# A change to a kernel

A Trainium2 kernel in raw Bass. Each change is traced through the code before it is run; then its result is given, and at the end why.

## The inputs

From the reference program:

~~~python
kernel_name = 'mk_sandwich_d2_jaxref_r8_4a3301'
~~~

The reference program's inputs, by name, type and shape:

~~~text
L0_attn_x: float32 [2, 1024, 128]
L0_attn_Wq: float32 [512, 128]
L0_attn_Wk: float32 [512, 128]
L0_attn_Wv: float32 [1024, 128]
L0_ffn_gate_w: float32 [8, 128]
L0_ffn_w1: float32 [8, 128, 128]
L0_ffn_b1: float32 [8, 128]
L0_ffn_w2: float32 [8, 128, 128]
L0_ffn_b2: float32 [8, 128]
L0_ffn_w3: float32 [8, 128, 128]
L0_ffn_b3: float32 [8, 128]
L0_ffn_sw1: float32 [256, 128]
L0_ffn_sw2: float32 [256, 128]
L0_ffn_sw3: float32 [128, 256]
L1_attn_Wq: float32 [128, 128]
L1_attn_bq: float32 [128]
L1_attn_Wk: float32 [128, 128]
L1_attn_bk: float32 [128]
L1_attn_Wv: float32 [128, 128]
L1_attn_bv: float32 [128]
L1_attn_Wo: float32 [128, 128]
L1_attn_bo: float32 [128]
L1_ffn_wqkv: float32 [2, 128, 1536]
L1_ffn_q_scale: float32 [2, 64]
L1_ffn_k_scale: float32 [2, 64]
L1_ffn_wo: float32 [2, 512, 128]
L1_ffn_ln_g: float32 [2, 128]
L1_ffn_ln_b: float32 [2, 128]
L1_ffn_w1: float32 [2, 128, 682]
L1_ffn_b1: float32 [2, 682]
L1_ffn_w2: float32 [2, 341, 128]
L1_ffn_b2: float32 [2, 128]
~~~

## The kernel

This version passes the check below. Parts that the changes do not touch are left out, as marked.

~~~python
from contextlib import ExitStack
import concourse.bass as bass
from concourse import mybir
F32 = mybir.dt.float32
BF16 = mybir.dt.bfloat16
U32 = mybir.dt.uint32
ALU = mybir.AluOpType
ACT = mybir.ActivationFunctionType
AX_X = mybir.AxisListType.X
P = 128
D = 128
BATCH, SEQ = 2, 1024
TOK = BATCH * SEQ
TILES = TOK // P
QT = SEQ // P
CH = 512
NCH = TOK // CH
# ... lines 18 to 23 left out
GROUPS = H1 // 4
STRIP = 32
DEPTH, H2, HD2, WIN = 2, 8, 64, 64
INNER = H2 * HD2
QK = 8.0
HID = int(D * 4 * 2 / 3)
ARENA = 15360
NPB = 4
class Chain:
    def __init__(self, eng, sem, base=0):
        self.eng, self.sem, self.base, self.n = eng, sem, base, 0
    def link(self, ins):
        ins.then_inc(self.sem, 1)
        self.n += 1
    def settle(self):
        self.eng.wait_ge(self.sem, self.base + self.n)
    def step(self, ins):
        self.link(ins)
        self.settle()
def build(nc, a, out, UNTIL=4):
    with ExitStack() as ctx:
        def sb(name, shape, dt=F32):
            return ctx.enter_context(nc.sbuf_tensor(name, shape, dt))
        def sem(name):
            return ctx.enter_context(nc.semaphore(name))
        x_sb = sb("x_sb", [P, TILES, D])
        xn = sb("xn", [P, TILES, D])
# ... lines 51 to 54 left out
        mv = sb("mv", [P, TILES, 2])
        sd = sb("sd", [P, TILES])
        rstd = sb("rstd", [P, TILES])
        eps_c = sb("eps_c", [P, 1])
        ps = ctx.enter_context(nc.psum_tensor("ps", [P, 8, CH], F32))
# ... lines 60 to 62 left out
        probs = sb("probs", [P, NPB, SEQ])
# ... lines 64 to 75 left out
        def carve(at, *shape):
            n = 1
            for x in shape:
                n *= x
            v = arena[:, at:at + n]
            if len(shape) > 1:
                names = "abcd"[:len(shape)]
                v = v.rearrange(f"p ({' '.join(names)}) -> p {' '.join(names)}",
                                **{c: x for c, x in zip(names[1:], shape[1:])})
            return v, at + n
        fnat, at = carve(0, 30, P)
        gnat = sb("gnat", [STRIP, P])
        fT, at = carve(at, E0 + 1, 3, P)
        swT, at = carve(at, 6, P)
        gateT = sb("gateT", [P, E0])
        work2 = sb("work2", [P, DEPTH * 3 * INNER])
        fb = sb("fb", [P, E0 + 1, 3])
        sel_f, at = carve(at, E0, 2, P)
        sel_f = sel_f[0:STRIP]
        sel, at = carve(at, (E0 + 1) * P)
# ... lines 96 to 124 left out
        c_sb, at = carve(0, 2, SEQ)
        c_T, at = carve(at, 4, SEQ)
        c_part = arena[:, ARENA - 6 * SEQ:ARENA].bitcast(BF16).rearrange("p (w b n c) -> p w b n c", w=2, b=2, n=3)
        oT1, at = carve(at, GROUPS + 1, SEQ)
        oT0, at = carve(at, GROUPS, SEQ)
# ... lines 130 to 134 left out
        SUB = P // WIN
# ... lines 136 to 141 left out
        rot_c, at = carve(0, TILES, 2, HD2)
        rot_s, at = carve(at, TILES, 2, HD2)
        base_c, at = carve(at, QT, 2, HD2)
        base_s, at = carve(at, QT, 2, HD2)
        mask_f, at = carve(at, 2, P)
        hT, at = carve(at, WIN + TOK)
        l_qkv, at = carve(at, 3 * INNER)
        l_o, at = carve(at, 4, P)
        l_up, at = carve(at, 2 * HID)
        l_down, at = carve(at, 3, P)
        w4up, at = carve(at, DEPTH, 2 * HID)
# ... lines 153 to 159 stand in the diff
        d_nm = sb("d_nm", [P, 2, H2])
        d_nm8 = sb("d_nm8", [P, 2, H2])
        d_sum = sb("d_sum", [P, 2, H2])
# ... lines 163 to 171 left out
        d_pT = pf[:, 2048:3072].rearrange("p (h c) -> p h c", h=H2)
        d_kT = pf[:, 3072:4096].rearrange("p (n m c) -> p n m c", n=2, m=4)
        d_qT = pf[:, 4096:4608].rearrange("p (m c) -> p m c", m=4)
        d_o = pf[:, 4608:5632].rearrange("p (n m c) -> p n m c", n=2, m=4)
        d_va = pf[:, 5632:6656].rearrange("p (n c) -> p n c", n=2)
        d_vs = pf[:, 6656:7680].rearrange("p (n c) -> p n c", n=2)
# ... lines 178 to 185 left out
        s_sd = sem("s_sd")
        s_xn = sem("s_xn")
        s_xTp = sem("s_xTp")
        s_xT = sem("s_xT")
        s_yp = sem("s_yp")
        s_dve = sem("s_dve")
        s_res = sem("s_res")
        s_y = [sem(f"s_y{n}") for n in range(4)]
        s_w0p = sem("s_w0p")
        s_w0t = sem("s_w0t")
        s_a_wst = sem("s_a_wst")
        s_a_projq = sem("s_a_projq")
# ... lines 198 to 283 left out
        s_d_m = sem("s_d_m")
        s_d_sq = sem("s_d_sq")
# ... lines 286 to 288 left out
        s_d_add = sem("s_d_add")
        s_d_kq = sem("s_d_kq")
        s_d_qkt = sem("s_d_qkt")
# ... lines 292 to 297 stand in the diff
        s_d_e = sem("s_d_e")
        s_d_rr = sem("s_d_rr")
        s_d_p = sem("s_d_p")
        s_d_pt = sem("s_d_pt")
        s_d_pT = sem("s_d_pT")
        s_d_o = sem("s_d_o")
        s_d_oT = sem("s_d_oT")
        s_d_w = sem("s_d_w")
        s_d_z = sem("s_d_z")
        s_d_chain = sem("s_d_chain")
        s_f_hT = sem("s_f_hT")
# ... lines 309 to 326 left out
        def _(sp):
            for b in range(BATCH):
                sp.dma_start(x_sb[:, b * QT:(b + 1) * QT, :],
# ... lines 330 to 359 left out
            def c_stack(g, b):
                for j in range(4):
                    head = bass.ds((4 * g + j) * HD1, HD1)
# ... lines 363 to 376 left out
            with sp.Fori(0, GROUPS - 1) as g:
                for b in range(BATCH):
                    sp.wait_ge(s_c_scores, 8 * QT * g + 4 * QT * (b + 1))
                    sp.sem_inc(s_c_go, 1)
                    c_stack(g + 1, b)
            sp.wait_ge(s_c_scores, 2 * CU * (GROUPS - 1) + 1)
            sp.sem_inc(s_c_st[0], STACK)
# ... lines 384 to 388 left out
            for l in range(DEPTH):
# ... lines 390 to 393 left out
                                     a["L1_ffn_b1"][l, HID * part + r:HID * part + r + n]
                                     .rearrange("(d o) -> d o", o=1)).then_inc(s_ld_d, 16)
                for m, w in enumerate(("L1_ffn_b2", "L1_ffn_ln_g", "L1_ffn_ln_b")):
                    sp.dma_start(b4[:, l, 6 + m:7 + m], a[w][l].rearrange("(d o) -> d o", o=1)).then_inc(s_ld_d, 16)
                for m, w in enumerate(("L1_ffn_q_scale", "L1_ffn_k_scale")):
                    sp.dma_start(qk_scale[:, l, m, :], a[w][l].partition_broadcast(P)).then_inc(s_ld_d, 16)
            sp.wait_ge(s_res, UNTIL)
            for b in range(BATCH):
                sp.dma_start(out[b].rearrange("(t p) d -> p t d", p=P),
                             x_sb[:, b * QT:(b + 1) * QT, :]).then_inc(s_out, 16)
            sp.wait_ge(s_out, 16 * BATCH)
        NU = 16
        def exists(t, shift):
            return not isinstance(t, int) or 0 <= t + shift < TILES
# ... lines 408 to 416 left out
        def _(pe):
            def norm_in(k):
                for g in range(NCH):
                    pe.wait_ge(s_xn, NCH * k + g + 1)
                    for i in range(4):
                        ins = pe.transpose(ps[:, g, i * P:(i + 1) * P], xn[:, 4 * g + i, :], ident[:, :])
                    ins.then_inc(s_xTp, 1)
            def norm_out(k, src=yT):
                for g in range(NCH):
                    for i in range(4):
                        t = 4 * g + i
                        ins = pe.transpose(ps[:, g, i * P:(i + 1) * P], src[:, t * P:(t + 1) * P], ident[:, :])
                    ins.then_inc(s_yp, 1)
# ... lines 430 to 473 left out
            with pe.Fori(0, PAIRS) as p:
                for b in range(BATCH):
                    n0 = 2 * NU * p + NU * b
                    m = 2 * p + b
                    def scores(u):
# ... lines 479 to 483 left out
                        elif u == 1:
# ... lines 485 to 536 left out
            norm_out(0)
# ... lines 538 to 610 left out
            norm_out(1)
# ... lines 612 to 749 left out
            norm_out(2)
            norm_in(3)
            pe.wait_ge(s_d_init, 1)
            with pe.Fori(0, DEPTH) as l:
                T0 = TILES * l
                def proj_qk(t, par):
                    n = T0 + t
                    pe.wait_ge(s_d_hq, n + 1)
                    if exists(t, -1):
                        pe.wait_ge(s_d_m, n)
                        pe.wait_ge(s_d_sq, n)
                    for i in range(2):
                        ins = pe.matmul(ps[:, i, :], hq[:, par, :], l_qkv[:, i * INNER:(i + 1) * INNER],
                                        start=True, stop=True)
# ... lines 764 to 769 stand in the diff
                            pe.wait_ge(s_d_pT, n - 1)
                        for i in range(2 * 4):
# ... lines 772 to 788 stand in the diff
                    if exists(t, -1):
                        pe.wait_ge(s_d_p, n)
                        for h in range(H2):
                            ins = pe.transpose(ps[:, 4 + h // 4, (h % 4) * P:(h % 4 + 1) * P],
                                               d_p[:, 1 - par, h, :], ident[:, :])
                        ins.then_inc(s_d_pt, 1)
                    if exists(t, 0):
                        if exists(t, -1):
                            pe.wait_ge(s_d_e, n)
                        for i in range(2):
                            pe.matmul(ps[:, 6 + i, :].rearrange("p (h c) -> p h c", c=P), ident_b[:, :],
                                      mask_b[:, bass.ds(t, 1), :].to_broadcast([P, 4, P]),
                                      start=True, stop=False, skip_group_check=True)
# ... lines 802 to 810 stand in the diff
                        ins.then_inc(s_d_s, 1)
                    if exists(t, -2):
                        pe.wait_ge(s_d_oT, n - 1)
# ... lines 814 to 829 stand in the diff
                            for i, v in enumerate((d_vs, d_va)):
                                ins = pe.matmul(ps[r:r + HD2, 2, m * P + i * WIN:m * P + (i + 1) * WIN],
                                                v[:, 1 - par, h * HD2:(h + 1) * HD2],
                                                d_pT[:, 4 * (h % 2) + m, i * WIN:(i + 1) * WIN], start=True, stop=True,
                                                skip_group_check=True)
                        ins.then_inc(s_d_o, 1)
                pe.wait_ge(s_d_wst, l + 1)
                proj_qk(0, 0)
                proj_qk(1, 1)
                walk(pe, step, TILES + 2)
                pe.wait_ge(s_f_hT, l + 1)
                for g in range(NCH):
                    for i in range(4):
                        t = 4 * g + i
                        ins = pe.transpose(ps[:, g, i * P:(i + 1) * P], hT[:, WIN + t * P:WIN + (t + 1) * P],
                                           ident[:, :])
                    ins.then_inc(s_f_hp, 1)
                for g in range(NCH):
                    pe.wait_ge(s_f_xn, NCH * l + g + 1)
                    for i in range(4):
                        ins = pe.transpose(ps[:, 4 + g, i * P:(i + 1) * P], xn[:, 4 * g + i, :], ident[:, :])
# ... lines 851 to 875 left out
            norm_out(3, xT)
        @block.vector
        def _(dve):
            ch = Chain(dve, s_dve)
            def normalise_stats(n, src):
                for t in range(TILES):
                    ch.link(dve.bn_stats(stats[:, t, :], src(t)))
                ch.settle()
                for t in range(TILES):
                    ins = dve.bn_aggr(mv[:, t, :], stats[:, t, :])
                ins.then_inc(s_var, 1)
                dve.wait_ge(s_sd, n)
                ch.step(dve.reciprocal(rstd[:, :], sd[:, :]))
            def norm_in(k):
                normalise_stats(2 * k + 1, lambda t: x_sb[:, t, :])
                for t in range(TILES):
                    ins = dve.tensor_scalar(xn[:, t, :], x_sb[:, t, :], mv[:, t, 0:1], rstd[:, t:t + 1],
                                            ALU.subtract, ALU.mult)
                    if t % 4 == 3:
                        ins.then_inc(s_xn, 1)
            def norm_out(k):
                def tile(t):
                    if t % 4 == 0:
                        dve.wait_ge(s_yp, NCH * k + t // 4 + 1)
                    return ps[:, t // 4, (t % 4) * P:(t % 4 + 1) * P]
                normalise_stats(2 * k + 2, tile)
                for t in range(TILES):
                    ch.link(dve.tensor_scalar(xn[:, t, :], ps[:, t // 4, (t % 4) * P:(t % 4 + 1) * P],
                                              mv[:, t, 0:1], rstd[:, t:t + 1], ALU.subtract, ALU.mult))
                ch.settle()
                dve.tensor_tensor(x_sb[:, :, :], x_sb[:, :, :], xn[:, :, :], ALU.add).then_inc(s_res, 1)
                dve.wait_ge(s_res, k + 1)
            dve.memset(w3o[:, :, :], 0.0)
            dve.memset(b4[:, :, :], 0.0).then_inc(s_ld_z, 1)
            dve.sem_inc(s_c_evB, 1)
            dve.memset(eps_c[:, :], EPS).then_inc(s_eps, 1)
            dve.sem_inc(s_a_evB, 1)
            dve.sem_inc(s_a_oadd, 1)
            dve.wait_ge(s_ld_x, 16 * BATCH)
            norm_in(0)
            for g, dst in enumerate((w0q[:, 0:4, :], w0k[:, 0:4, :], w0v[:, 0:2, :], w0v[:, 2:4, :])):
                dve.wait_ge(s_w0p, g + 1)
                ch.link(dve.tensor_copy(dst, ps[:, 4 + g, :].rearrange("p (n c) -> p n c", n=dst.shape[1])))
            ch.settle()
# ... lines 920 to 922 left out
            for g in range(9):
# ... lines 924 to 929 left out
                elif g < 8:
# ... lines 931 to 953 left out
            with dve.Fori(0, PAIRS) as p:
                for b in range(BATCH):
# ... lines 956 to 962 left out
                    def rrecip(u):
# ... lines 964 to 966 left out
                        dve.tensor_scalar(probs[:, u % NPB, :], probs[:, u % NPB, :], rrow[:, u:u + 1], None,
                                          ALU.mult).then_inc(s_a_norm, 1)
# ... lines 969 to 973 left out
                    def add_out(qc):
# ... lines 975 to 977 left out
                        dve.tensor_tensor(y, ps[:, 6 + qc, :], y, ALU.add).then_inc(s_a_oadd, 1)
# ... lines 979 to 992 left out
            dve.sem_inc(s_y[0], 1)
            norm_out(0)
# ... lines 995 to 999 left out
            ch.step(dve.tensor_reduce(gmax[:, :], lg, AX_X, ALU.max))
            dve.tensor_tensor(gw[:, 0], lg, per_token(gmax[:, :]), ALU.subtract).then_inc(s_gshift, 1)
            dve.wait_ge(s_gexp, 1)
            ch.step(dve.tensor_reduce(gsum[:, :], gw[:, 1], AX_X, ALU.add))
            ch.step(dve.reciprocal(gmax[:, :], gsum[:, :]))
            ch.step(dve.tensor_tensor(gw[:, 2], gw[:, 1], per_token(gmax[:, :]), ALU.mult))
            for t in range(TILES):
                ch.link(dve.max(gw[:, 3, t, :], gw[:, 2, t, :]))
            ch.settle()
            for t in range(TILES):
                ch.link(dve.max_index(top_i[:, t, :], gw[:, 3, t, :], gw[:, 2, t, :]))
            ch.settle()
            ch.step(dve.tensor_copy(gw[:, 4], top_i[:, :, :]))
            for r in range(2):
                ch.link(dve.tensor_tensor(gw[:, 5 + r], iota8[:, :, :], per_token(gw[:, 4, :, r]), ALU.is_equal))
            ch.settle()
            ch.step(dve.tensor_tensor(G[:, :, 24:32], gw[:, 5], gw[:, 6], ALU.add))
            gb = e_sg[:, 0, 0:3 * TILES * E0 // 2].bitcast(BF16).rearrange("p (n t e) -> p n t e", t=TILES, e=E0)
            rest = gw[:, 2]
            for r in range(3):
                ch.step(dve.tensor_copy(gb[:, r], rest))
                ch.step(dve.tensor_copy(G[:, :, 8 * r:8 * r + 8], gb[:, r]))
                if r < 2:
                    ch.step(dve.tensor_tensor(gw[:, 5 + r], rest, gb[:, r], ALU.subtract))
                    rest = gw[:, 5 + r]
            dve.sem_inc(s_G, 1)
            for k in range(2 * NCH):
                dve.wait_ge(s_sh_u, k + 1)
                dve.wait_ge(s_sh_silu, k + 1)
                dve.tensor_tensor(e_sh[:, k % 2, :], ps[:, 2 + k % 2, :], e_sg[:, k % 2, :], ALU.mult)\
# ... lines 1030 to 1035 left out
            with dve.Fori(0, E0 // 2) as i:
                n0 = 2 * NCH * i
                def scale(k):
# ... lines 1039 to 1042 left out
                    dve.tensor_tensor(e_xs[:, k % 2, :], ps[:, k % 2, :], xT[:, c * CH:(c + 1) * CH], ALU.mult)\
                       .then_inc(s_e_xs, 1)
                scale(0)
                for k in range(2 * NCH):
# ... lines 1047 to 1051 left out
                    dve.scalar_tensor_tensor(out=e_t3[:, k % 2, :], in0=ps[:, 5 + k % 2, :], scalar=e_b[:, s, 2:3],
                                             in1=e_mask[:, k % 2, :], op0=ALU.add, op1=ALU.mult)\
# ... lines 1054 to 1057 left out
                    dve.scalar_tensor_tensor(out=e_t[:, k % 2, :], in0=ps[:, 7, :], scalar=e_b[:, s, 1:2],
                                             in1=e_t3[:, k % 2, :], op0=ALU.add, op1=ALU.mult)\
# ... lines 1060 to 1064 left out
            norm_out(1)
            norm_in(2)
            dve.wait_ge(s_c_bp, 1)
            dve.tensor_tensor(bias_y[:, :], ps[:, 4, 0:1], b3o[:, :], ALU.add).then_inc(s_c_by, 1)
            def c_table(g, j):
                dve.tensor_scalar(c_T[:, j, :], rel[:, :], slopes[:, bass.ds(4 * g + j, 1)], None, ALU.mult)\
# ... lines 1071 to 1074 left out
            def c_divide(f, b, g, half):
# ... lines 1076 to 1079 left out
                dve.tensor_tensor(o, ps[:, 5, :], c_o[:, n], ALU.mult).then_inc(s_c_oT, 1)
            for b in range(BATCH):
                q = probs[:, 2 * b, :]
                dve.wait_ge(s_c_proj, 2 * b + 1)
                dve.tensor_scalar(q.rearrange("p (n c) -> p n c", n=2), ps[:, 4 * b:4 * b + 2, :], b3n[:, 0:1],
                                  HD1 ** -0.5, ALU.add, ALU.mult).then_inc(s_c_qe, 1)
                dve.wait_ge(s_c_qe, b + 1)
                ch.step(dve.tensor_copy(c_part[:, 0, b, 0, :], q))
                ch.step(dve.tensor_tensor(q, q, c_part[:, 0, b, 0, :], ALU.subtract))
                ch.step(dve.tensor_copy(c_part[:, 0, b, 1, :], q))
                dve.tensor_tensor(c_part[:, 0, b, 2, :], q, c_part[:, 0, b, 1, :], ALU.subtract).then_inc(s_c_pq, 1)
# ... lines 1091 to 1094 left out
            ch.step(dve.memset(rowsum[:, :], 1.0))
            def c_bias(n0, u):
# ... lines 1097 to 1101 left out
                dve.sem_inc(s_c_go, 1)
                s2 = ps[:, 2 * (u % 2):2 * (u % 2) + 2, :].rearrange("p n c -> p (n c)")[:, 0:w]
                dve.tensor_tensor_reduce(c_sb[:, u % 2, 0:w], s2, c_T[:, j, SEQ - w:SEQ], 1.0, -3.0e38,
                                         ALU.add, ALU.max, cmax[:, u:u + 1]).then_inc(s_c_bias, 1)
                dve.wait_ge(s_c_bias, n0 + u + 1)
                dve.tensor_scalar(negmax[:, u:u + 1], cmax[:, u:u + 1], -1.0, None, ALU.mult)\
# ... lines 1108 to 1146 left out
            c_divide(2 * GROUPS, 0, GROUPS, 1)
            norm_out(2)
            norm_in(3)
# ... lines 1150 to 1155 stand in the diff
            ch.settle()
            for b in range(BATCH):
                ch.link(dve.tensor_copy(mask_b[:, b * QT, :], mask_f[:, 0, :]))
# ... lines 1159 to 1164 stand in the diff
                T0 = TILES * l
                lch = Chain(dve, s_d_chain, PER_LAYER * l)
                def shift():
                    lch.link(dve.tensor_copy(hT[0:64, WIN:WIN + TOK], xT[0:64, :]))
                    for b in range(BATCH):
                        lch.link(dve.tensor_copy(hT[64:P, WIN + b * SEQ + 1:WIN + (b + 1) * SEQ],
                                                 xT[64:P, b * SEQ:(b + 1) * SEQ - 1]))
                    lch.settle()
                lch.link(dve.tensor_copy(l_qkv, w4qkv[:, l, :]))
                lch.link(dve.tensor_copy(l_up, w4up[:, l, :]))
                lch.link(dve.tensor_copy(l_o, w4o[:, l, :, :]))
                lch.link(dve.tensor_copy(l_b[:, :], b4[:, l, :]))
                for m, (r, n) in enumerate(M1):
                    lch.link(dve.tensor_copy(l_down[0:n, m, :], w4down[0:n, l, m, :]))
                sc = qk_scale[:, l, :, :]
                for b in range(BATCH):
                    t0 = b * QT
                    for n in range(2):
                        lch.link(dve.tensor_tensor(rot_c[:, t0:t0 + QT, n, :], base_c[:, :, n, :],
                                                   sc[:, n:n + 1, :].to_broadcast([P, QT, HD2]), ALU.mult))
                        for half in range(2):
                            d, e = 32 * half, 32 * (1 - half)
                            lch.link(dve.tensor_tensor(rot_s[:, t0:t0 + QT, n, d:d + 32], base_s[:, :, n, d:d + 32],
                                                       sc[:, n:n + 1, e:e + 32].to_broadcast([P, QT, 32]), ALU.mult))
                shift()
                dve.sem_inc(s_d_wst, 1)
                def copy_hq(t, par):
                    if exists(t, -2):
                        dve.wait_ge(s_d_qkp, T0 + t - 1)
                    dve.tensor_scalar(hq[:, par, :], hT[:, bass.ds(WIN + t * P, P)], 0.0, None, ALU.add)\
                       .then_inc(s_d_hq, 1)
# ... lines 1196 to 1202 stand in the diff
                    qk = ps[:, 0:2, :].rearrange("p n (h d) -> p n h d", d=HD2)
                    mA = d_mA[:, par, :].rearrange("p (n h d) -> p n h d", n=2, d=HD2)
                    mB = d_mB[:, par, :].rearrange("p (n h d) -> p n h d", n=2, d=HD2)
                    def heads(v):
                        return v.rearrange("p t n d -> p n t d").to_broadcast([P, 2, H2, v.shape[3]])
                    dve.wait_ge(s_d_sq, n + 1)
                    dve.tensor_tensor(mA, qk, heads(rot_c[:, bass.ds(t, 1), :, :]), ALU.mult)
                    for d, e in ((0, 32), (32, 0)):
                        ins = dve.tensor_tensor(mB[:, :, :, d:d + 32], qk[:, :, :, e:e + 32],
                                                heads(rot_s[:, bass.ds(t, 1), :, d:d + 32]), ALU.mult)
                    ins.then_inc(s_d_m, 1)
                    dve.tensor_reduce(ss[:, par, :], d_sq[:, par, :].rearrange("p (h d) -> p h d", d=HD2),
                                      AX_X, ALU.add).then_inc(s_d_ss, 1)
                    dve.wait_ge(s_d_ss, n + 1)
# ... lines 1217 to 1222 stand in the diff
                        dve.wait_ge(s_d_pt, n)
                        dve.tensor_copy(d_pT[:, :, :].rearrange("p h c -> p (h c)"),
                                        ps[:, 4:6, :].rearrange("p n c -> p (n c)")).then_inc(s_d_pT, 1)
                    if exists(t, 0):
                        dve.wait_ge(s_d_s, n + 1)
                        dve.tensor_reduce(d_nm[:, par, :], ps[:, 6:8, :].rearrange("p n (h c) -> p (n h) c", c=P),
                                          AX_X, ALU.max).then_inc(s_d_nm, 1)
                        dve.wait_ge(s_d_nm, n + 1)
                        dve.tensor_scalar(d_nm8[:, par, :], d_nm[:, par, :], -QK, None, ALU.mult)\
                           .then_inc(s_d_nm8, 1)
                    if exists(t, -2):
                        dve.wait_ge(s_d_w, n - 1)
                        z = xT[:, bass.ds((t - 2) * P, P)]
                        dve.tensor_tensor(z, ps[:, 3, 0:P], z, ALU.add).then_inc(s_d_z, 1)
                    if exists(t, 3):
                        copy_hq(t + 3, 1 - par)
                    if exists(t, 1):
                        copy_hv(t + 1, 1 - par)
                    if exists(t, 0):
                        dve.wait_ge(s_d_e, n + 1)
                        dve.reciprocal(d_rr[:, par, :], d_sum[:, par, :]).then_inc(s_d_rr, 1)
                copy_hq(0, 0)
                copy_hq(1, 1)
                rotate(0, 0)
                copy_hq(2, 0)
# ... lines 1248 to 1254 stand in the diff
                    if t % 4 == 0:
                        dve.wait_ge(s_f_hp, NCH * l + t // 4 + 1)
                    lch.link(dve.bn_stats(stats[:, t, :], ps[:, t // 4, (t % 4) * P:(t % 4 + 1) * P]))
                lch.settle()
                dve.sem_inc(s_f_go, 1)
                for t in range(TILES):
                    ins = dve.bn_aggr(mv[:, t, :], stats[:, t, :])
                ins.then_inc(s_f_var, 1)
                dve.wait_ge(s_f_sd, l + 1)
                lch.step(dve.reciprocal(rstd[:, :], sd[:, :]))
                for t in range(TILES):
                    ins = dve.tensor_scalar(xn[:, t, :], ps[:, t // 4, (t % 4) * P:(t % 4 + 1) * P],
                                            mv[:, t, 0:1], rstd[:, t:t + 1], ALU.subtract, ALU.mult)
                    if t % 4 == 3:
                        ins.then_inc(s_f_xn, 1)
                def add_down(c):
                    dve.wait_ge(s_f_y, NCH * l + c + 1)
                    z = xT[:, c * CH:(c + 1) * CH]
                    dve.scalar_tensor_tensor(out=z, in0=ps[:, 6 + c % 2, :], scalar=l_b[:, 6:7], in1=z,
                                             op0=ALU.add, op1=ALU.add).then_inc(s_f_z, 1)
                for c in range(NCH):
                    for m, (r, n) in enumerate(M1):
# ... lines 1277 to 1279 left out
                        dve.scalar_tensor_tensor(out=gbuf[0:n, c % 2, m, :], in0=ps[0:n, 3 + m, :],
                                                 scalar=l_b[0:n, m:m + 1], in1=gbuf[0:n, c % 2, m, :],
                                                 op0=ALU.add, op1=ALU.mult).then_inc(s_f_u, 1)
# ... lines 1283 to 1287 left out
            norm_out(3)
        @block.scalar
        def _(act):
            def norm_in(k):
                act.wait_ge(s_var, 2 * k + 1)
                act.activation(sd[:, :], mv[:, :, 1], ACT.Sqrt, bias=eps_c[:, 0:1]).then_inc(s_sd, 1)
                for g in range(NCH):
                    act.wait_ge(s_xTp, NCH * k + g + 1)
                    act.copy(xT[:, g * CH:(g + 1) * CH], ps[:, g, :]).then_inc(s_xT, 1)
            def norm_out(k):
                act.wait_ge(s_var, 2 * k + 2)
                act.activation(sd[:, :], mv[:, :, 1], ACT.Sqrt, bias=eps_c[:, 0:1]).then_inc(s_sd, 1)
            act.sem_inc(s_a_evA, 1)
            act.wait_ge(s_eps, 1)
            norm_in(0)
            def a_evac_q(m):
                act.wait_ge(s_a_projq, m)
                act.copy(q_st[:, :].rearrange("p (n c) -> p n c", n=2), ps[:, 0:2, :]).then_inc(s_a_q, 1)
            def a_evac_v(m):
                act.wait_ge(s_a_projv0, m)
                act.copy(v_st[:, 0:4, :].rearrange("p (n k) c -> p n (k c)", n=2), ps[:, 0:2, :]).then_inc(s_a_v0, 1)
# ... lines 1309 to 1311 left out
            with act.Fori(0, PAIRS) as p:
                for b in range(BATCH):
# ... lines 1314 to 1322 left out
                    def copy_out(u):
                        act.wait_ge(s_a_trans, 2 * (n0 + u) + 1)
                        c, q = u // 4, (u % 4) * P
                        act.copy(probsT[:, c % 2, 0:4, q:q + P],
# ... lines 1327 to 1335 left out
            norm_out(0)
# ... lines 1337 to 1339 left out
            for k in range(2 * NCH):
# ... lines 1341 to 1346 left out
                if k >= 3 and k % 2 == 1:
                    c = k // 2 - 1
                    act.wait_ge(s_sh_z, c + 1)
                    act.copy(yT[:, c * CH:(c + 1) * CH], ps[:, 4 + c % 2, :]).then_inc(s_sh_y, 1)
            act.wait_ge(s_sh_z, NCH)
            act.copy(yT[:, (NCH - 1) * CH:NCH * CH], ps[:, 4 + (NCH - 1) % 2, :]).then_inc(s_sh_y, 1)
            for g in range(NCH):
                act.wait_ge(s_gTp, g + 1)
                act.copy(gT[:, g * CH:(g + 1) * CH], ps[0:STRIP, 6 + g % 2, :]).then_inc(s_gT, 1)
            with act.Fori(0, E0 // 2) as i:
                n0 = 2 * NCH * i
                def mask(k):
# ... lines 1359 to 1361 left out
                    act.copy(e_mask[:, k % 2, :], ps[:, 2, :]).then_inc(s_e_mask, 1)
# ... lines 1363 to 1369 left out
            norm_out(1)
            norm_in(2)
            act.sem_inc(s_c_evA, 1)
            act.sem_inc(s_c_o, 1)
            def c_key(b, part):
# ... lines 1375 to 1382 left out
                act.copy(c_part[:, 1, b, part, :], k).then_inc(s_c_ke, 1)
            def c_keep_sums(f):
                act.wait_ge(s_c_rrp, f + 1)
                act.copy(c_rT[:, :], ps[0:STRIP, 5, 0:P]).then_inc(s_c_rT, 1)
# ... lines 1387 to 1390 left out
            act.copy(v_nat[:, :, :].rearrange("p (n k) c -> p n (k c)", n=4), ps[:, 0:4, :]).then_inc(s_c_v, 1)
# ... lines 1392 to 1404 left out
            def c_out(m, qt):
# ... lines 1406 to 1408 left out
                act.copy(c_o[:, qt * P:(qt + 1) * P], ps[:, 6 + qt % 2, 0:P]).then_inc(s_c_o, 1)
            def c_out_last(m):
                act.wait_ge(s_c_pv, QT * m + 1)
                act.copy(c_o[:, (QT - 1) * P:QT * P], ps[:, 7, 0:P]).then_inc(s_c_o, 1)
            c_soft(0, 0, 0, 0)
            c_soft(0, 0, 0, 1)
            with act.Fori(0, GROUPS) as g:
                for b in range(BATCH):
# ... lines 1417 to 1419 left out
                    def copy_out(u):
# ... lines 1421 to 1423 left out
                        act.copy(c_pT[:, qt % 2, j, 0:k, :],
# ... lines 1425 to 1451 left out
            act.sem_inc(s_y[2], 1)
            norm_out(2)
            norm_in(3)
            with act.Fori(0, DEPTH) as l:
                T0 = TILES * l
                def square(t, par):
                    act.wait_ge(s_d_qkp, T0 + t + 1)
                    act.activation(d_sq[:, par, :], ps[:, 0:2, :].rearrange("p n c -> p (n c)"), ACT.Square)\
# ... lines 1460 to 1476 stand in the diff
                                                 ACT.Exp, bias=d_nm8[:, par, h:h + 1], scale=QK,
                                                 accum_out=d_sum[:, par, h:h + 1])
                        ins.then_inc(s_d_e, 1)
                    if exists(t, -1):
                        act.wait_ge(s_d_o, n)
                        act.copy(d_o[:, 1 - par, :, :], ps[:, 2, :].rearrange("p (m c) -> p m c", m=4))\
                           .then_inc(s_d_oT, 1)
                square(0, 0)
                square(1, 1)
                walk(act, step, TILES + 1)
                act.wait_ge(s_f_var, l + 1)
                act.activation(sd[:, :], mv[:, :, 1], ACT.Sqrt, bias=eps_c[:, 0:1]).then_inc(s_f_sd, 1)
# ... lines 1489 to 1500 left out
            norm_out(3)
        @block.gpsimd
        def _(pool):
            def a_weights(p):
                pool.tensor_copy(wq_st[:, :], w0q[:, p, :])
                pool.tensor_copy(wk_st[:, :], w0k[:, p, :])
                pool.tensor_copy(wv_st[:, :], w0v[:, p, :]).then_inc(s_a_wst, 1)
            pool.wait_ge(s_w0t, 1)
            a_weights(0)
            with pool.Fori(0, PAIRS) as p:
                for b in range(BATCH):
                    if b == 1:
                        pool.wait_ge(s_a_scores, 2 * NU * p + NU + 1)
                        a_weights(p + 1)
            pool.sem_inc(s_e_y, 2)
            pool.wait_ge(s_sh_y, NCH)
            with pool.Fori(0, E0 // 2) as i:
                for k in range(2 * NCH):
                    c = k % NCH
                    y = yT[:, c * CH:(c + 1) * CH]
                    pool.wait_ge(s_e_t, 2 * NCH * i + k + 1)
                    pool.wait_ge(s_e_y, 2 * NCH * i + k + 2)
                    pool.tensor_tensor(y, y, e_t[:, k % 2, :], ALU.add).then_inc(s_e_y, 1)
            pool.wait_ge(s_e_y, E0 * NCH + 2)
            pool.sem_inc(s_y[1], 1)
            pool.memset(v_st[:, :, :], 0.0).then_inc(s_c_vz, 1)
            for b in range(BATCH):
                k = probs[:, 2 * b + 1, :]
                pool.wait_ge(s_c_ke, 3 * b + 2)
                pool.tensor_tensor(k, k, c_part[:, 1, b, 0, :], ALU.subtract).then_inc(s_c_kr, 1)
                pool.wait_ge(s_c_ke, 3 * b + 3)
                pool.wait_ge(s_c_kr, 2 * b + 1)
                pool.tensor_tensor(c_part[:, 1, b, 2, :], k, c_part[:, 1, b, 1, :], ALU.subtract).then_inc(s_c_kr, 1)
                pool.wait_ge(s_c_kr, 2 * b + 2)
                pool.sem_inc(s_c_pk, 1)
            def c_values(g, b):
                pool.tensor_copy(c_v[:, b, :, :].rearrange("p k (j e) -> p k j e", j=4)[:, :, :, 0:HD1],
                                 v_nat[:, b * QT:(b + 1) * QT, bass.ds(4 * HD1 * g, 4 * HD1)]
                                 .rearrange("p k (j e) -> p k j e", j=4)).then_inc(s_c_vst, 1)
            pool.wait_ge(s_c_v, 1)
            pool.wait_ge(s_c_vz, 1)
            c_values(0, 0)
            c_values(0, 1)
            with pool.Fori(0, GROUPS - 1) as g:
                for b in range(BATCH):
                    pool.wait_ge(s_c_pv, 2 * QT * g + QT * (b + 1) + 1)
                    c_values(g + 1, b)
            pool.wait_ge(s_d_init, 1)
            with pool.Fori(0, DEPTH) as l:
                T0 = TILES * l
                def unit_norm(t, par):
                    n = T0 + t
                    kq = d_kq[par]
                    pool.wait_ge(s_d_m, n + 1)
                    pool.tensor_tensor(kq, d_mA[:, par, :], d_mB[:, par, :], ALU.add).then_inc(s_d_add, 1)
                    pool.wait_ge(s_d_cl, n + 1)
                    pool.tensor_tensor(ss[:, par, :], ss[:, par, :], half_c[:, :], ALU.pow).then_inc(s_d_rn, 1)
                    pool.wait_ge(s_d_add, n + 1)
                    pool.wait_ge(s_d_rn, n + 1)
                    v = kq.rearrange("p (h d) -> p h d", d=HD2)
# ... lines 1561 to 1573 stand in the diff
def _constants():
    import numpy as np
    f = np.float32
    c = {"c_ident": np.eye(128, dtype=f)}
    e, part, r = np.meshgrid(np.arange(E0), np.arange(2), np.arange(STRIP), indexing="ij")
    pick = np.where(part == 0, (r < 24) & (r % 8 == e), r == 24 + e).astype(f)
    c["c_sel"] = np.ascontiguousarray(np.broadcast_to(pick.transpose(2, 0, 1)[..., None], (STRIP, E0, 2, P)))
    c["c_iota8"] = np.ascontiguousarray(np.broadcast_to(np.arange(E0, dtype=f), (P, TILES, E0)))
    p, k = np.arange(P)[:, None], np.arange(SEQ)[None, :] - (SEQ - P)
    c["c_rel"] = np.where(k <= p, k - p, -1e32).astype(f)
    c["c_slopes"] = np.ascontiguousarray(np.broadcast_to(
        np.power(f(2.0 ** (-8.0 / H1)), np.arange(1, H1 + 5, dtype=f)), (P, H1 + 4))).astype(f)
    r, q, s = np.meshgrid(np.arange(STRIP), np.arange(QT), np.arange(P), indexing="ij")
    c["c_selq"] = ((r // 4 == q) & (r % 4 == s // STRIP)).astype(f)
    half = np.arange(0, HD2, 2, dtype=f)
    pos = np.arange(SEQ, dtype=f)
    angle = pos[:, None] * (f(1.0) / np.power(f(10000.0), half / f(HD2)))[None, :]
    base = (half + f(0.4 * HD2)) / f(1.4 * HD2)
    scale = np.power(base[None, :], ((pos - SEQ // 2) / f(WIN // 2))[:, None])
    cos, sin = np.cos(angle), np.sin(angle)
    both = lambda u, v: np.concatenate([u, v], axis=1)
    c["c_rotc"] = np.stack([both(cos * scale, cos * scale), both(cos / scale, cos / scale)], 1).astype(f)
    c["c_rots"] = np.stack([both(-sin * scale, sin * scale), both(-sin / scale, sin / scale)], 1).astype(f)
# ... lines 1597 to 1602 stand in the diff
    "L0_attn_x",
    "L0_attn_Wq",
    "L0_attn_Wk",
# ... lines 1606 to 1649 left out
~~~

## The check

Each version is built for the chip and then run in the instruction-level simulator with its race detector on. The run must end, and the outputs must be finite and agree with the reference within bounds. A version can fail by a data race, a semaphore race, a deadlock, NaN or inf, wrong values, a read of memory that it has not written, or a refusal by the build. The simulator fills memory that was never written with NaN and refuses most reads of bytes that still belong to an earlier tile. The race detector takes semaphore waits and drains, with what follows from them, as order. Queue order serves between TensorE's matmuls and transposes, except in the row-tile case below; on another engine it does not order a compute instruction's write after an earlier compute instruction's read, whatever the distance. It also counts as data races, when nothing orders them, two engines on one PSUM bank and 32-partition quadrant, reads included; two matmuls from different row tiles of one tiling mode into one bank and quadrant; and two Pool instructions in which different Q7 cores both read or both write the same 16 partitions, the cores being counted from each operand's start partition. A wait on an engine's compute instruction covers its earlier compute instructions. Most reads of SBUF or PSUM bytes last written under another tensor's name are refused, padding included.

## Change 1, to the kernel above

~~~diff
--- before.py
+++ after.py
@@ -153,7 +153,7 @@
         w4down, at = carve(at, DEPTH, 3, P)
         qk_scale, at = carve(at, DEPTH, 2, HD2)
         hq, at = carve(at, 2, P)
-        hv, at = carve(at, 2, P + WIN)
+        hv, at = carve(at, 2, P)
         assert at <= ARENA
         l_b = sb("l_b", [P, 9])
         ss = sb("ss", [P, 2, 2 * H2])
@@ -292,6 +292,7 @@
         s_d_qT = sem("s_d_qT")
         s_d_kT = sem("s_d_kT")
         s_d_v = sem("s_d_v")
+        s_d_vs = sem("s_d_vs")
         s_d_s = sem("s_d_s")
         s_d_nm = sem("s_d_nm")
         s_d_nm8 = sem("s_d_nm8")
@@ -764,6 +765,8 @@
                     ins.then_inc(s_d_qkp, 1)
                 def step(t, par):
                     n = T0 + t
+                    if exists(t, 2):
+                        proj_qk(t + 2, par)
                     if exists(t, 0):
                         pe.wait_ge(s_d_kq, n + 1)
                         if exists(t, -2):
@@ -772,17 +775,13 @@
                             ins = pe.transpose(ps[:, 4 + i // 4, (i % 4) * P:(i % 4 + 1) * P],
                                                d_kq[par][:, i * P:(i + 1) * P], ident[:, :])
                         ins.then_inc(s_d_qkt, 1)
-                    if exists(t, 2):
-                        proj_qk(t + 2, par)
                     if exists(t, 0):
                         pe.wait_ge(s_d_hv, n + 1)
                         if exists(t, -2):
-                            pe.wait_ge(s_d_oT, n - 1)
-                        elif exists(t, -1):
+                            pe.wait_ge(s_d_z, n - 1)
+                        if exists(t, -1):
                             pe.wait_ge(s_d_v, n)
-                        pe.matmul(ps[:, 2, :], hv[:, par, WIN:WIN + P], l_qkv[:, 2 * INNER:3 * INNER],
-                                  start=True, stop=True)
-                        pe.matmul(ps[:, 3, :], hv[:, par, 0:P], l_qkv[:, 2 * INNER:3 * INNER],
+                        pe.matmul(ps[:, 3, :], hv[:, par, :], l_qkv[:, 2 * INNER:3 * INNER],
                                   start=True, stop=True).then_inc(s_d_vp, 1)
                         pe.wait_ge(s_d_qT, n + 1)
                         pe.wait_ge(s_d_kT, n + 1)
@@ -802,9 +801,9 @@
                         for h in range(H2):
                             r, m = HD2 * (h % 2), h // 2
                             o = ps[:, 6 + h % 2, m * P:(m + 1) * P]
-                            pe.matmul(o[0:WIN, 0:WIN], d_qT[r:r + HD2, m, 0:WIN], d_kT[r:r + HD2, 1 - par, m, WIN:P],
+                            pe.matmul(o[0:WIN, 0:WIN], d_qT[r:r + HD2, m, 0:WIN], d_kT[r:r + HD2, par, m, 0:WIN],
                                       start=False, stop=False, skip_group_check=True)
-                            pe.matmul(o[0:WIN, WIN:P], d_qT[r:r + HD2, m, 0:WIN], d_kT[r:r + HD2, par, m, 0:WIN],
+                            pe.matmul(o[0:WIN, WIN:P], d_qT[r:r + HD2, m, 0:WIN], d_kT[r:r + HD2, 1 - par, m, WIN:P],
                                       start=False, stop=False, skip_group_check=True)
                             ins = pe.matmul(o[WIN:P, :], d_qT[r:r + HD2, m, WIN:P], d_kT[r:r + HD2, par, m, :],
                                             start=False, stop=True, skip_group_check=True)
@@ -814,16 +813,16 @@
                         if exists(t, 0):
                             pe.wait_ge(s_d_v, n + 1)
                         elif t == TILES + 1:
-                            pe.wait_ge(s_d_z, n - 2)
+                            pe.wait_ge(s_d_z, n - 1)
                         for m in range(4):
                             ins = pe.matmul(ps[:, 3, 0:P], l_o[:, m, :], d_o[:, par, m, :],
                                             start=(m == 0), stop=(m == 3))
                         ins.then_inc(s_d_w, 1)
                     if exists(t, -1):
                         pe.wait_ge(s_d_pT, n)
-                        if exists(t, 0):
-                            pe.wait_ge(s_d_v, n + 1)
-                        elif exists(t, -2):
+                        pe.wait_ge(s_d_vs, n)
+                        pe.wait_ge(s_d_v, n)
+                        if exists(t, -2):
                             pe.wait_ge(s_d_oT, n - 1)
                         for h in range(H2):
                             r, m = HD2 * (h % 2), h // 2
@@ -1150,6 +1149,7 @@
             ch.link(dve.memset(half_c[:, :], -0.5))
             ch.link(dve.tensor_copy(ident_b[:, :], ident[:, :]))
             ch.link(dve.memset(hT[:, :], 0.0))
+            ch.link(dve.memset(d_vs[:, 0, :], 0.0))
             ch.link(dve.memset(d_kT[:, :, :, :], 0.0))
             dve.wait_ge(s_ld_r, 16 * 3)
             ch.link(dve.tensor_copy(mask_b, mask_f[:, 1:2, :].to_broadcast([P, TILES, P])))
@@ -1159,6 +1159,7 @@
             ch.settle()
             dve.wait_ge(s_ld_d, 16 * 31)
             dve.wait_ge(s_xT, NCH * 4)
+            dve.sem_inc(s_d_z, 1)
             dve.sem_inc(s_d_init, 1)
             PER_LAYER = 42
             with dve.Fori(0, DEPTH) as l:
@@ -1196,7 +1197,7 @@
                 def copy_hv(t, par):
                     if exists(t, -2):
                         dve.wait_ge(s_d_vp, T0 + t - 1)
-                    dve.tensor_scalar(hv[:, par, :], hT[:, bass.ds(t * P, P + WIN)], 0.0, None, ALU.add)\
+                    dve.tensor_scalar(hv[:, par, :], hT[:, bass.ds(WIN + t * P, P)], 0.0, None, ALU.add)\
                        .then_inc(s_d_hv, 1)
                 def rotate(t, par):
                     n = T0 + t
@@ -1217,6 +1218,15 @@
                     dve.tensor_scalar(ss[:, par, :], ss[:, par, :], 1e-24, None, ALU.max).then_inc(s_d_cl, 1)
                 def step(t, par):
                     n = T0 + t
+                    if exists(t, 0):
+                        if exists(t, -1):
+                            dve.wait_ge(s_d_v, n)
+                            if exists(t, -2):
+                                dve.wait_ge(s_d_o, n - 1)
+                            dve.tensor_scalar(d_vs[WIN:P, par, :], d_va[WIN:P, 1 - par, :], 0.0, None, ALU.add)\
+                               .then_inc(s_d_vs, 1)
+                        else:
+                            dve.sem_inc(s_d_vs, 1)
                     if exists(t, 2):
                         rotate(t + 2, par)
                     if exists(t, -1):
@@ -1248,7 +1258,7 @@
                 copy_hv(0, 0)
                 rotate(1, 1)
                 walk(dve, step, TILES + 2)
-                dve.wait_ge(s_d_z, T0 + TILES)
+                dve.wait_ge(s_d_z, T0 + TILES + 1)
                 shift()
                 dve.sem_inc(s_f_hT, 1)
                 for t in range(TILES):
@@ -1460,17 +1470,19 @@
                        .then_inc(s_d_sq, 1)
                 def step(t, par):
                     n = T0 + t
+                    if exists(t, 2):
+                        square(t + 2, par)
                     if exists(t, 0):
                         act.wait_ge(s_d_qkt, n + 1)
                         act.copy(d_qT, ps[:, 4, :].rearrange("p (m c) -> p m c", m=4)).then_inc(s_d_qT, 1)
                         act.copy(d_kT[:, par, :, :], ps[:, 5, :].rearrange("p (m c) -> p m c", m=4))\
                            .then_inc(s_d_kT, 1)
-                    if exists(t, 2):
-                        square(t + 2, par)
                     if exists(t, 0):
                         act.wait_ge(s_d_vp, n + 1)
-                        act.copy(d_va[:, par, :], ps[:, 2, :])
-                        act.copy(d_vs[:, par, :], ps[:, 3, :]).then_inc(s_d_v, 1)
+                        if exists(t, -1):
+                            act.wait_ge(s_d_vs, n)
+                        act.copy(d_va[:, par, :], ps[:, 3, :])
+                        act.copy(d_vs[0:WIN, par, :], ps[0:WIN, 3, :]).then_inc(s_d_v, 1)
                         act.wait_ge(s_d_nm8, n + 1)
                         for h in range(H2):
                             ins = act.activation(d_p[:, par, h, :], ps[:, 6 + h // 4, (h % 4) * P:(h % 4 + 1) * P],
@@ -1561,13 +1573,13 @@
                     pool.tensor_tensor(v, v, ss[:, par, :].unsqueeze(2).to_broadcast([P, 2 * H2, HD2]), ALU.mult)\
                         .then_inc(s_d_kq, 1)
                 def step(t, par):
-                    if exists(t, 2):
-                        unit_norm(t + 2, par)
                     if exists(t, 0):
                         v = d_p[:, par, :, :]
                         pool.wait_ge(s_d_rr, T0 + t + 1)
                         pool.tensor_tensor(v, v, d_rr[:, par, :].unsqueeze(2).to_broadcast([P, H2, P]), ALU.mult)\
                             .then_inc(s_d_p, 1)
+                    if exists(t, 2):
+                        unit_norm(t + 2, par)
                 unit_norm(0, 0)
                 unit_norm(1, 1)
                 walk(pool, step, TILES)
@@ -1597,6 +1609,8 @@
     q, k = np.arange(P)[:, None], np.arange(P)[None, :]
     seen = (q % WIN <= k) & (k <= q % WIN + WIN)
     first = seen & ~((q < WIN) & (k < WIN))
+    swap = lambda m: np.where(q < WIN, np.roll(m, WIN, axis=1), m)
+    first, seen = swap(first), swap(seen)
     c["c_mask"] = np.ascontiguousarray(np.where(np.stack([first, seen], 1), 0.0, NEG).astype(f))
     return c
 _INS = [
~~~

### Trace

**Step 1, the hunks.**
- `hv` shrinks from P + WIN to P columns.
- New semaphore `s_d_vs`.
- PE: `proj_qk(t + 2, par)` (banks 0, 1) moves ahead of the wait on `s_d_kq`. The V projection becomes one matmul into bank 3, waiting on `s_d_z` and `s_d_v`.
- Scores: the key halves for queries 0:64 are swapped. The last `w` waits on `s_d_z` at n - 1. PV waits on `s_d_vs` and `s_d_v`.
- DVE: memset of `d_vs[:, 0, :]`, one extra `s_d_z` increment, new `copy_hv` offset, a copy into `d_vs[WIN:P]` heading `step`, and the layer-end wait plus one.
- ACT: `square(t + 2)` moves first; V is evacuated from bank 3 only.
- Pool: `unit_norm(t + 2)` moves behind the `d_p` scaling.
- Host mask: rows q < WIN rolled by 64.

**Step 2, values.** For queries 0:64, columns 0:64 of the scores now use `d_kT[par, 0:WIN]` (own keys) and columns 64:128 use `d_kT[1 - par, WIN:P]` (previous keys). `swap` rolls the mask by 64 for q < WIN, which matches. `d_vs` rows 0:64 hold the current V and rows 64:128 the previous tile's rows 64:128, the same key order. For t = 0 and t = 8 the previous half is masked by `first`. `d_vs[WIN:P, 0]` is zero from the memset in layer 0 and old finite data in layer 1. `copy_hv` reads from WIN + t*P, ending at WIN + 2048 for t = 15, in bounds. Values agree.

**Step 3, bank 3.** Does `vp` of tile t overwrite something unread? With the extra increment `s_d_z` stands at n after DVE step t, so n - 1 means the z of step t - 1 has been read. At t = 2, layer 0, the wait is for 1, met by `dve.sem_inc(s_d_z, 1)`. `s_d_v` at n covers ACT's read of tile t - 1. `w` of step t waits for `s_d_v` n + 1, and z waits for `w`, so ACT and DVE never share the bank. At t = 16 no z wait stands before `w`, but `pe.wait_ge(s_d_p, n)` leads through `s_d_rr` of tile 15, issued after the z of step 15. At t = 17 the wait n - 1 = T0 + 16 names the z of step 16. Bank 3 holds.

**Step 4, `d_vs` and `d_va`.** DVE writes `d_vs[WIN:P, par]` at step t after `s_d_o` n - 1, which is the PV of step t - 1, the last reader of that slot. It reads `d_va[1 - par]` after `s_d_v` n. ACT overwrites `d_va[par]` after `s_d_vs` n, the DVE copy of step t - 1. PV of step t waits for n on `s_d_vs` and `s_d_v`; step 0's `sem_inc` makes T0 + 1 for t = 1. Both operands of the copy start at partition 64 in SBUF, so quadrants agree. Every increment of `s_d_vs` comes from DVE in its order. These accesses are ordered.

**Step 5, bank 2.** PV alone writes it now. The PV of step t waits for `s_d_oT` n - 1 when t ≥ 2. Its first write in a layer comes at step 1, later than the old one at step 0. It is ordered.

**Step 6, the moved projection: banks and `d_sq`.** `proj_qk(t + 2)` waits for `s_d_hq` n + 3, `s_d_m` n + 2 and `s_d_sq` n + 2, all made in step t - 1 of DVE and ACT. Banks 0 and 1 are free by then. `square(t + 2)` overwrites `d_sq[par]`, last read by the reduce of `rotate(t)`; `s_d_m` at n + 2 comes from `rotate(t + 1)`, which is later on DVE. Those are safe.

**Step 7, what else hung on the old position.** `rotate(t + 2, par)` in DVE step t writes `d_mA[:, par, :]`, `d_mB` and `ss[:, par, :]`. The last reader of these slots is Pool's `unit_norm(t)`: `pool.tensor_tensor(kq, d_mA[:, par, :], d_mB[:, par, :], ALU.add)`, then the pow on `ss` and the multiply reading it. Which wait orders DVE behind Pool?
Before the change: `dve.wait_ge(s_d_sq, n + 1)` with n of tile t + 2 led to `square(t + 2)`, to `s_d_qkp`, to PE's projection, which stood behind `pe.wait_ge(s_d_kq, n + 1)`, the end of `unit_norm(t)`. After the change the projection stands before that wait, and `square(t + 2)` stands before `s_d_qkt`. That path is gone.

**Step 8, another path?** Take t = 0. DVE: `sem_inc(s_d_vs)`, then `rotate(2, 0)` waits for `s_d_sq` 3. ACT's `square(2, 0)` waits for `s_d_qkp` 3. PE's `proj_qk(2)` waits for `s_d_hq` 3, `s_d_m` 2 and `s_d_sq` 2. All come from DVE, ACT and PE; none needs Pool's `unit_norm(0)`. So DVE's write of `d_mA[:, 0, :]` for tile 2 is unordered with Pool's read for tile 0.
Middle trip: PE step t - 1 waited for `s_d_kq` n, which is tile t - 1, and `s_d_p` n - 1, which is Pool's scaling of tile t - 2. The old Pool order put `unit_norm(t)` ahead of that scaling, so it would have covered it. The new order puts it behind. The new DVE waits, `s_d_v` n and `s_d_o` n - 1, lead only to PE step t - 1. No path remains, and `rotate` itself has no wait on a Pool semaphore. `ss[:, par, :]` has the same hole, with Pool writing it as well.

**Step 9, the other Pool move.** `d_kq[par]` is overwritten by `unit_norm(t + 2)` after the scaling of tile t, hence after `s_d_rr`, the scores and the transposes of tile t. That closes. For deadlock, each step needs only results of earlier steps or of parts already issued: Pool's scaling of t waits for DVE step t, and PE needs `unit_norm(t + 2)` only at step t + 2. No cycle appears.

**Step 10, weighing.** The build meets no new illegal operand: the narrow slices start at partitions 0 and 64, and `hv` only shrinks. The values and the new semaphore counts are right. The fault is the lost order between Pool's reads of `d_mA`, `d_mB`, `ss` and DVE's `rotate` two tiles later. It is missing already at t = 0 in layer 0 on every schedule, so the forecast is that the race detector reports a data race there.

Verdict before the run: it fails with a data race (chance of passing: 6 in 100).

### Result

The version failed with a data race.

~~~text
RaceCondition: Single-core race (core 0)
WRITE(probs) without proper synchronization with prior op READ(probs) which is Pool instruction #69, but this WRITE is only synchronized with Pool instructions through #68.
Prior Instruction I-8017 :  PL TensorTensor wait:S[s_d_m]>=R[Pool_tmp_8014] out=[dt.float32@q_st_set:[[1024, 128], [1, 1024]]] in=[dt.float32@probs_set:[[4096, 128], [1, 1024]], dt.float32@probs_set+2048:[[4096, 128], [1, 1024]]] op=AluOpType.add  update:S[s_d_add]++1
Current Instruction I-5843 : DVE TensorTensor wait:S[s_d_sq]>=R[DVE_tmp_5840] out=[dt.float32@probs_set:[[4096, 128], [1, 1024]]] in=[dt.float32@ps_set:[[4096, 128], [1, 1024]], dt.float32@arena_set+256:[[15360, 128], [64, 2], [0, 8], [1, 64]]] op=AluOpType.mult 
~~~

## Trying a fix

Steps 7 and 8 found it: Pool's I-8017, instruction #69, reads `d_mA` and `d_mB` in `probs`; DVE's I-5843 in `rotate` overwrites `d_mA`, ordered only through #68. A repair must order `rotate(t)` behind `unit_norm(t - 2)`. A direct `s_d_kq` wait also covers `ss` and keeps both moves.

~~~diff
--- before.py
+++ after.py
@@ -1207,4 +1207,6 @@
                     def heads(v):
                         return v.rearrange("p t n d -> p n t d").to_broadcast([P, 2, H2, v.shape[3]])
+                    if exists(t, -2):
+                        dve.wait_ge(s_d_kq, n - 1)
                     dve.wait_ge(s_d_sq, n + 1)
                     dve.tensor_tensor(mA, qk, heads(rot_c[:, bass.ds(t, 1), :, :]), ALU.mult)
~~~

Inside `rotate`, the count n - 1 names the multiply ending `unit_norm(t - 2)`, past its reads of `d_mA`, `d_mB` and `ss`. That unit needs only DVE work two steps back, and `unit_norm(0)` and `unit_norm(1)` precede the Pool loop, so no cycle appears. Layer starts are covered by the previous layer's final `s_d_z` wait. The remaining risk is a second lost order, above all among the `d_vs` and bank 3 changes or in left-out lines. Chance of passing: 88 in 100.

The patched version passed the check.

The pass confirms that a direct `s_d_kq` wait in `rotate` cures the race while both moves stay; the patched version was not run on a chip. The wait holds the `d_mA` products until `unit_norm(t - 2)` ends, although only `ss` needs its multiply finished. The `ss` cover and the layer starts were not tested alone.

## Why change 1 failed

The deciding rule, from the check, is that a write must be ordered after another engine's earlier read by semaphore waits or drains, directly or through a chain of them. Before change 1 the place of `proj_qk(t + 2, par)` behind `pe.wait_ge(s_d_kq, n + 1)` protected these lines. So did the place of `square(t + 2, par)` behind `act.wait_ge(s_d_qkt, n + 1)`, since those transposes follow the same `s_d_kq` wait; change 1 moved both. The Trainium skill's architecture overview says that engines run in parallel and that unsynchronised access to the same memory is a real hazard. A chip is therefore exposed too: if Pool lags, it adds tile 2's products for tile 0 (not run).

The trace in hindsight. Steps 7 and 8 decided it: they named the lost `s_d_kq` path and the pair at t = 0. The hole named for `ss` comes from the same lost path; the message does not report it, so the failing run does not test it separately. The failing run stopped at the race, but the patched version keeps every hunk of change 1 and passed, so the closings of steps 2 to 5 and 9 agree with a whole run as well as with a recount of the `s_d_z`, `s_d_vs` and `s_d_v` values.

To carry over. When a projection or other producer is moved ahead of a wait, list every buffer that later engines reuse through that wait's chain, here `d_mA`, `d_mB` and `ss`, and check that another semaphore path still covers the slow reader.
